# A change to a kernel

A Trainium2 kernel in raw Bass. Each change is traced through the code before it is run; then its result is given, and at the end why.

## The inputs

From the reference program:

~~~python
kernel_name = 'mk_adj_preln_d2_adj_r2_a67a7a'
_drawn_inputs = setup_inputs
def setup_inputs(seed: int=0):
    np.random.seed(seed)
    _w = jnp.asarray
    def _rec_inputs():
        import jax
        import jax.numpy as jnp
        _gk = jax.random.key(seed)
        x = -0.0005207 + 1.001 * jax.random.normal(jax.random.fold_in(_gk, 1), (4096, 128), jnp.float32)
        _a = jax.random.bernoulli(jax.random.fold_in(_gk, 2), 0.00390625, (4096, 4096))
        adj = _a.astype(jnp.int32)
        return (x, adj)
    x, adj = _rec_inputs()
    def _L0_gnn_setup():
        import jax, jax.numpy as jnp
        import numpy as np
        NEG_INF = -9000000000000000.0
        key = jax.random.key(seed)
        k1, k2, k3, k4 = jax.random.split(key, 4)
        N, F_IN, F_OUT = (4096, 128, 128)
        x = jax.random.normal(k1, (N, F_IN), dtype=jnp.float32)
        adj = jax.random.randint(k2, (N, N), 0, 2, dtype=jnp.int32)
        W = jax.random.normal(k3, (F_OUT, F_IN), dtype=jnp.float32) * (1.0 / np.sqrt(F_IN))
        a = jax.random.normal(k4, (2 * F_OUT,), dtype=jnp.float32) * (1.0 / np.sqrt(2 * F_OUT))
        return {'x': x, 'adj': adj, 'W': W, 'a': a}
    _L0_gnn_all = _L0_gnn_setup()
    _L0_gnn_in = {k: v for k, v in _L0_gnn_all.items() if k in ('W', 'a')}
    del _L0_gnn_all
    def _L1_gnn_setup():
        import jax, jax.numpy as jnp
        import numpy as np
        N = 4096
        IN_FEATS = 128
        OUT_FEATS = 128
        key = jax.random.key(seed)
        k_adj, k_x, k_att, k_w = jax.random.split(key, 4)
        adjacency = jax.random.randint(k_adj, (N, N), 0, 2, dtype=jnp.int32)
        inputs = jax.random.normal(k_x, (N, IN_FEATS), dtype=jnp.float32)
        attention_projection = jax.random.normal(k_att, (N, N), dtype=jnp.float32)
        W = jax.random.normal(k_w, (IN_FEATS, OUT_FEATS), dtype=jnp.float32) / np.sqrt(IN_FEATS)
        b = jnp.zeros((OUT_FEATS,), dtype=jnp.float32)
        return {'adjacency': adjacency, 'inputs': inputs, 'attention_projection': attention_projection, 'W': W, 'b': b}
    _L1_gnn_all = _L1_gnn_setup()
    _L1_gnn_in = {k: v for k, v in _L1_gnn_all.items() if k in ('W', 'b')}
    del _L1_gnn_all
    return {'x': x, 'adj': adj, 'L0_gnn_W': _L0_gnn_in['W'], 'L0_gnn_a': _L0_gnn_in['a'], 'L1_gnn_W': _L1_gnn_in['W'], 'L1_gnn_b': _L1_gnn_in['b']}
def setup_inputs(seed=0):
    import zlib
    import numpy as np
    out = dict(_drawn_inputs(seed))
    spreads = {'L1_gnn_b': (0.0, 0.553)}
    factors = {}
    for name, (base, spread) in spreads.items():
        noise = np.random.default_rng([zlib.crc32(name.encode()), seed]).standard_normal(out[name].shape)
        drawn = base * np.exp(spread * noise) if base else spread * noise
        out[name] = jnp.asarray(drawn.astype(out[name].dtype))
    for name, factor in factors.items():
        out[name] = (out[name] * factor).astype(out[name].dtype)
    return out
~~~

## The kernel

This version passes the check below. Parts that the changes do not touch are left out, as marked.

~~~python
from contextlib import ExitStack
import concourse.bass as bass
from concourse import mybir
ALU = mybir.AluOpType
ACT = mybir.ActivationFunctionType
F32 = mybir.dt.float32
F16 = mybir.dt.float16
F8 = mybir.dt.float8e4
U8 = mybir.dt.uint8
U32 = mybir.dt.uint32
I32 = mybir.dt.int32
AX_X = mybir.AxisListType.X
P = 128
N = 4096
F = 128
NJ = N // P
IG = 512
NG = N // IG
NB = IG // P
CJ = 4
NCH = NJ // CJ
HJ = 2
RAW = 4
CH = CJ * IG
SLOTS = 5
SPILL = NG - SLOTS
ONE = 0x38
SC = 4096.0
EPS = 1e-5
# ... lines 30 to 35 stand in the diff
    return bass.ds(start, size)
# ... lines 37 to 43 stand in the diff
        def ps(name):
            return ctx.enter_context(nc.psum_tensor(name, [P, 512], F32))
        def sem(name):
            return ctx.enter_context(nc.semaphore(name))
        M = sb("M", [P, SLOTS * NJ * IG], U8)
        raw = sb("raw", [P, RAW * HJ * IG], I32)
        key = sb("key", [P, 2 * CH], U8)
        pos = sb("pos", [P, 2 * CH], U8)
        neg = sb("neg", [P, 2 * CH], U8)
        s_row = sb("s_row", [P, N], F32)
        s_now = sb("s_now", [P, IG], F32)
        XAB = sb("XAB", [P, 2 * NJ * 2 * W], F16)
        XA = XAB[:, 0:NJ * 2 * W].rearrange("p (j k w) -> p j k w", k=2, w=W)
        XB = XAB[:, NJ * 2 * W:].rearrange("p (j k w) -> p j k w", k=2, w=W)
        h2 = sb("h2", [P, NJ * 2 * F], F16)
        x = sb("x", [P, NJ * F], F32)
        ident = sb("ident", [P, P], F32)
        ones = sb("ones", [P, P], F32)
        w0 = sb("w0", [P, F], F32)
        w0t = sb("w0t", [P, F], F32)
# ... lines 64 to 86 stand in the diff
        uT = sb("uT", [P, IG], F32)
        z = sb("z", [P, NB], F32)
        rv = sb("rv", [P, NB], F32)
        gst = sb("gst", [P, NB * 6], F32)
        gmv = sb("gmv", [P, NB * 2], F32)
        gve = sb("gve", [P, NB], F32)
# ... lines 93 to 129 stand in the diff
        neg_made = sem("neg_made")
        block_summed = sem("block_summed")
        xab_made = sem("xab_made")
        u_high = sem("u_high")
        u_low = sem("u_low")
        u_made = sem("u_made")
        dve_epi = sem("dve_epi")
        u_whole = sem("u_whole")
        u_turned = sem("u_turned")
        ut_here = sem("ut_here")
        att_made = sem("att_made")
        x1_made = sem("x1_made")
        var_made = sem("var_made")
        h2_made = sem("h2_made")
        agg_summed = sem("agg_summed")
        agg_here = sem("agg_here")
# ... lines 146 to 162 stand in the diff
        gmv3 = gmv[:, :].rearrange("p (j k) -> p j k", k=2)
        def back_of(g):
            w = NJ * IG
            if g < 2:
                return XAB[:, :].bitcast(U8)[:, g * w:(g + 1) * w]
            return s_row[:, :].bitcast(U8)
        block = ctx.enter_context(nc.Block())
        @block.sync
        def _(sp):
# ... lines 172 to 179 stand in the diff
                             adj_in[ds(g * P, P), h * HJ * IG:(h + 1) * HJ * IG]).then_inc(raw_here[b], 16)
            for h in range(RAW):
                load(0, h)
            sp.dma_start(w0t[:, :], w0t_in).then_inc(w_here, 16)
            sp.dma_start(w1[:, :], w1_in).then_inc(w_here, 16)
            sp.dma_start(b1[:, :], b1_in.partition_broadcast(P)).then_inc(w_here, 16)
            for h in range(RAW, 2 * NCH):
                sp.wait_ge(mask_made, h - RAW + 1)
                load(0, h)
            with sp.Fori(1, NG) as g:
                for h in range(2 * NCH):
                    sp.wait_ge(mask_made, g * 2 * NCH + (h - RAW + 1))
                    load(g, h)
            for g in range(NG):
                sp.wait_ge(o_made, (g + 1) * NB)
                w = IG
                i = (g + SPILL) % NG
                sp.dma_start(out[:, i * w:(i + 1) * w], x[:, i * w:(i + 1) * w]).then_inc(stored, 16)
            sp.wait_ge(stored, 16 * NG)
        @block.gpsimd
        def _(pool):
            p = nc.gpsimd
            p.memset(half[:, :], -0.5).then_inc(consts, 1)
            p.memset(ones[:, :], 1.0).then_inc(consts, 1)
            p.memset(lone[:, F:W], float(N)).then_inc(consts, 1)
            p.memset(ident[:, :], 0.0).then_inc(consts, 1)
            pool.wait_ge(consts, 4)
# ... lines 207 to 221 stand in the diff
                pool.dma_start(spill[:, g * w:(g + 1) * w], M[:, g * w:(g + 1) * w]).then_inc(spilled, 16)
            def deviations(g):
                pool.wait_ge(var_made, g + 1)
                p.tensor_scalar(gve[:, :], gmv3[:, :, 1], EPS, 1.0, ALU.add, ALU.mult).then_inc(pool_epi, 1)
                p.tensor_scalar(gnm[:, :], gmv3[:, :, 0], -SC, 0.0, ALU.mult, ALU.add).then_inc(devs_made, 1)
                pool.wait_ge(pool_epi, g + 1)
                p.tensor_tensor(grs[:, :], gve[:, :], half[:, 0:NB], ALU.pow).then_inc(devs_made, 1)
            for g in range(SPILL):
                spill_group(g)
                deviations(g)
            pool.wait_ge(spilled, 16 * SPILL)
            pool.wait_ge(neg_made, SPILL * NCH)
            p.memset(freed[:, 1:2], 0.0).then_inc(slot_free, SPILL)
            for g in range(SPILL, NG - 1):
                deviations(g)
            pool.wait_ge(block_summed, NG * NCH * NB)
            for g in range(SPILL):
                w = NJ * IG
                pool.dma_start(back_of(g), spill[:, g * w:(g + 1) * w]).then_inc(back, 16)
            deviations(NG - 1)
# ... lines 242 to 257 stand in the diff
                if c == 0:
                    act.wait_ge(row_now, g + 1)
                if not (isinstance(t, int) and t < 2):
                    act.wait_ge(neg_made, t - 1)
            def keys(c):
                o = (c % 2) * CH
                for k in range(KACT):
                    j = c * CJ + k
                    last = a(key[:, o + k * IG:o + (k + 1) * IG].bitcast(F8), s_now[:, :], ACT.Relu,
                             bias=bsj[:, j:j + 1], scale=BIG, saturate=False)
                last.then_inc(act_keys, 1)
            def masks(g, c):
                for k in range(2):
                    h = 2 * c + k
                    b = h % RAW
                    act.wait_ge(raw_here[b], 16 * (g * (2 * NCH // RAW) + h // RAW + 1))
                    a(M[:, ds((g % SLOTS) * (NJ * IG) + h * HJ * IG, HJ * IG)],
                      raw[:, b * HJ * IG:(b + 1) * HJ * IG],
                      ACT.Copy, scale=float(ONE)).then_inc(mask_made, 1)
            def high_parts(g):
                for b in range(NB):
                    act.wait_ge(block_summed, g * (NCH * NB) + ((NCH - 1) * NB + b + 1))
                    a(u[:, b * W:(b + 1) * W], acc[b][:, 0:W], ACT.Copy,
                      scale=Es[:, ds(g * NB + b, 1)]).then_inc(u_high, 1)
            def turned(g):
                act.wait_ge(u_turned, g + 1)
                a(uT[:, :], aux[2][:, :], ACT.Copy).then_inc(ut_here, 1)
            def centred(g):
                act.wait_ge(devs_made, 2 * g + 2)
                for b in range(NB):
                    last = a(tt[:, b * F:(b + 1) * F], x[:, ds(g * IG + b * F, F)], ACT.Relu,
                             bias=gnm[:, b:b + 1], scale=SC)
                last.then_inc(act_scaled, 1)
                act.wait_ge(act_scaled, g + 1)
                for b in range(NB):
# ... lines 293 to 326 stand in the diff
                for c in range(NCH):
                    keys_free(g, c, g * NCH + c)
                    masks(g, c)
                    keys(c)
                    if c == 1:
                        high_parts(g - 1)
                    if c == 3:
                        turned(g - 1)
                    if c == 7:
                        centred(g - 1)
            high_parts(NG - 1)
            turned(NG - 1)
            centred(NG - 1)
            for n in range(NG):
# ... lines 341 to 343 left out
                a(uT[:, :], aux[n % 2][:, :], ACT.Copy, scale=1.0 / SC).then_inc(agg_here, 1)
        @block.vector
        def _(dve):
            v = nc.vector
            x1_due = dve.alloc_register("x1_due")
            dve.reg_mov(x1_due, 1)
            stats_due = dve.alloc_register("stats_due")
            dve.reg_mov(stats_due, 3)
            n = [0]
            def step(ins):
                n[0] += 1
# ... lines 355 to 396 stand in the diff
                    j = c * CJ + k
# ... lines 398 to 432 stand in the diff
                dve.wait_ge(mask_made, t * 2 + 2)
                dve.wait_ge(act_keys, t + 1)
                if not (isinstance(t, int) and t < 2):
                    dve.wait_ge(block_summed, (t - 1) * NB)
                dve.wait_ge(keys_made, t + 1)
                v.tensor_tensor(pos[:, o:o + CH].bitcast(U32), m, key[:, o:o + CH].bitcast(U32),
                                ALU.bitwise_and).then_inc(pos_made, 1)
                dve.wait_ge(pos_made, t + 1)
                v.tensor_tensor(neg[:, o:o + CH].bitcast(U32), m, pos[:, o:o + CH].bitcast(U32),
                                ALU.bitwise_xor).then_inc(neg_made, 1)
            def gather(g):
                for b in range(NB):
                    dve.wait_ge(u_high, g * NB + b + 1)
                    ub = u[:, b * W:(b + 1) * W]
                    v.scalar_tensor_tensor(ub, acc[b][:, W:2 * W], Es[:, ds(g * NB + b, 1)], ub,
                                           ALU.mult, ALU.add).then_inc(u_low, 1)
                    dve.wait_ge(u_low, g * NB + b + 1)
                    v.scalar_tensor_tensor(ub, acc[b][:, 2 * W:3 * W], Es[:, ds(g * NB + (NJ + b), 1)], ub,
                                           ALU.mult, ALU.add).then_inc(u_made, 1)
            def complete(g):
# ... lines 453 to 456 left out
                for b in range(NB):
                    ub = u[:, b * W:(b + 1) * W]
                    last = v.scalar_tensor_tensor(ub, lone[:, :], z[:, b:b + 1], ub, ALU.mult, ALU.add)
# ... lines 460 to 462 left out
            def residual(g):
                dve.wait_ge(att_made, g + 1)
                dve.wait_ge(dve_epi, g * EPI + 2)
                for b in range(NB):
                    xb = x[:, ds(g * IG + b * F, F)]
                    last = v.scalar_tensor_tensor(xb, aux[3][:, b * F:(b + 1) * F], rv[:, b:b + 1], xb,
                                                  ALU.mult, ALU.add)
                last.then_inc(x1_made, 1)
                if isinstance(g, int):
# ... lines 472 to 474 left out
                for b in range(NB):
                    last = v.bn_stats(gst[:, b * 6:(b + 1) * 6], x[:, ds(g * IG + b * F, F)])
                last.then_inc(dve_epi, 1)
                if isinstance(g, int):
                    dve.wait_ge(dve_epi, g * EPI + 3)
                else:
                    wait_next(dve, dve_epi, stats_due, EPI)
                for b in range(NB):
                    last = v.bn_aggr(gmv[:, 2 * b:2 * b + 2], gst[:, b * 6:(b + 1) * 6])
                last.then_inc(var_made, 1)
            def low_normal(g):
                dve.wait_ge(act_high, g + 1)
                for b in range(NB):
                    last = v.scalar_tensor_tensor(h2[:, ds(g * 2 * IG + (2 * b + 1) * F, F)],
                                                  tt[:, b * F:(b + 1) * F], grs[:, b:b + 1],
# ... lines 490 to 505 stand in the diff
                    t = g * NCH + c
                    if c + 1 < NCH:
                        keys(g, c + 1, t + 1)
                    split(g, c, t)
                    if c == 0:
                        gather(g - 1)
                    if c == 1:
                        complete(g - 1)
                    if c == 5:
                        residual(g - 1)
                low_normal(g - 1)
            gather(NG - 1)
            complete(NG - 1)
            residual(NG - 1)
            low_normal(NG - 1)
            dve.wait_ge(w_here, 48)
            for n in range(NG):
                i = (n + SPILL) % NG
# ... lines 524 to 526 left out
                for b in range(NB):
                    v.tensor_tensor(tt[:, b * F:(b + 1) * F], acc[n % 2][:, b * F:(b + 1) * F], b1[:, :],
                                    ALU.add).then_inc(y_used, 1)
                for b in range(NB):
                    dve.wait_ge(y_used, n * NB + b + 1)
                    xb = x[:, i * IG + b * F:i * IG + (b + 1) * F]
                    v.scalar_tensor_tensor(xb, tt[:, b * F:(b + 1) * F], 0.0, xb, ALU.max,
                                           ALU.add).then_inc(o_made, 1)
        @block.tensor
        def _(pe):
            mm = nc.tensor.matmul
            chunks_due = pe.alloc_register("chunks_due")
# ... lines 539 to 594 stand in the diff
                        dn = neg[:, q:q + P].bitcast(F8)
                        mm(acc[b][:, 0:2 * W], dp, XA[:, j, :, :].rearrange("p k w -> p (k w)"),
                           start=first, stop=end, skip_group_check=True)
                        mm(acc[b][:, 2 * W:3 * W], dn, XB[:, j, 0, :], start=False, stop=False,
                           skip_group_check=True)
                        last = mm(acc[b][:, 2 * W:3 * W], dn, XB[:, j, 1, :], start=False, stop=end,
                                  skip_group_check=True)
                    last.then_inc(block_summed, 1)
            def turn(g):
                pe.wait_ge(u_whole, g + 1)
                for b in range(NB):
                    last = nc.tensor.transpose(aux[2][:, b * P:(b + 1) * P], u[:, b * W:b * W + F], ident[:, :])
                last.then_inc(u_turned, 1)
            def project(g):
                pe.wait_ge(ut_here, g + 1)
                for b in range(NB):
                    last = mm(aux[3][:, b * F:(b + 1) * F], uT[:, b * P:(b + 1) * P], w0t[:, :],
                              start=True, stop=True, skip_group_check=True)
# ... lines 613 to 625 stand in the diff
                    chunk(g, c, g * NCH + c)
                    if c == 1:
                        turn(g - 1)
                    if c == 3:
                        project(g - 1)
            def project_y(n):
                pe.wait_ge(agg_here, n + 1)
                if n >= 2:
                    pe.wait_ge(o_made, (n - 1) * NB)
                for b in range(NB):
                    last = mm(acc[n % 2][:, b * F:(b + 1) * F], uT[:, b * P:(b + 1) * P], w1[:, :],
                              start=True, stop=True, skip_group_check=True)
                last.then_inc(y_made, 1)
            for n in range(NG):
                i = (n + SPILL) % NG
# ... lines 641 to 644 left out
                for j in range(NJ):
                    if n == 0 and j % NB == 0:
                        pe.wait_ge(h2_made, j // NB + 1)
                    src = back_of(i) if i < SPILL else M[:, (i % SLOTS) * NJ * IG:(i % SLOTS + 1) * NJ * IG]
                    for k in range(2):
                        last = mm(aux[n % 2][:, :], h2[:, (2 * j + k) * F:(2 * j + k + 1) * F],
                                  src[:, j * IG:(j + 1) * IG].bitcast(F8),
                                  start=(j == 0 and k == 0), stop=(j == NJ - 1 and k == 1))
                    if n == 0 and j == 7:
                        turn(NG - 1)
                    if n == 0 and j == 15:
                        project(NG - 1)
# ... lines 657 to 659 left out
            project_y(NG - 1)
def kernel(x, adj, L0_gnn_W, L0_gnn_a, L1_gnn_W, L1_gnn_b):
# ... lines 662 to 666 left out
    x, adj, w0, a, w1, b1 = (np.asarray(t) for t in (x, adj, L0_gnn_W, L0_gnn_a, L1_gnn_W, L1_gnn_b))
    arrays = {
        "x_dram": flat(x.reshape(NJ, P, F).transpose(1, 0, 2)).reshape(P, NJ * F),
        "adj_dram": flat(adj.T.reshape(NJ, P, NG, IG).transpose(2, 1, 0, 3)).reshape(NG * P, NJ * IG),
        "w0_dram": flat(w0),
        "w0t_dram": flat(w0.T),
        "a_dram": flat(a.reshape(2, F).T),
        "w1_dram": flat(w1),
        "b1_dram": flat(b1),
    }
    nc = bacc.Bacc("TRN2", target_bir_lowering=False, num_devices=1)
    args = [nc.dram_tensor(k, t.shape, mybir.dt.from_np(t.dtype), kind="ExternalInput").ap()
# ... lines 679 to 685 stand in the diff
~~~

## The check

Each version is built for the chip and then run in the instruction-level simulator with its race detector on. The run must end, and the outputs must be finite and agree with the reference within bounds. A version can fail by a data race, a semaphore race, a deadlock, NaN or inf, wrong values, a read of memory that it has not written, or a refusal by the build. The simulator fills memory that was never written with NaN and refuses most reads of bytes that still belong to an earlier tile.

## Change 1, to the kernel above

~~~diff
--- before.py
+++ after.py
@@ -30,6 +30,7 @@
 W = F + 1
 XQ = 4
 QB = NJ // XQ
+HF = 4
 KACT = 1
 BIG = 2.0 ** 120
 def ds(start, size):
@@ -37,7 +38,7 @@
 def wait_next(eng, sem, level, step):
     eng.wait_ge(sem, level)
     eng.reg_add(level, level, step)
-def gat_sum_kernel(nc, x_in, adj_in, w0_in, w0t_in, a_in, w1_in, b1_in, out, spill):
+def gat_sum_kernel(nc, x_in, adj_in, w0_in, w0t_in, a_in, w1_in, b1_in, out, spill, s_dram):
     with ExitStack() as ctx:
         def sb(name, shape, dt):
             return ctx.enter_context(nc.sbuf_tensor(name, shape, dt))
@@ -64,23 +65,24 @@
         w1 = sb("w1", [P, F], F32)
         b1 = sb("b1", [P, F], F32)
         a2 = sb("a2", [P, 2], F32)
-        wa = sb("wa", [P, 2], F32)
-        wrow = sb("wrow", [P, P], F32)
+        wa = sb("wa", [P, 2 * F], F32)
         st = sb("st", [P, NJ * 6], F32)
         mv = sb("mv", [P, NJ * 2], F32)
         ve = sb("ve", [P, NJ], F32)
         rs = sb("rs", [P, NJ], F32)
+        rsc = sb("rsc", [P, NJ], F32)
         nm = sb("nm", [P, NJ], F32)
-        nr = sb("nr", [P, NJ], F32)
         half = sb("half", [P, QB], F32)
-        s_cols = sb("s_cols", [P, NJ, 2], F32)
+        s_raw = sb("s_raw", [P, 2 * NJ], F32)
+        s_cols = sb("s_cols", [P, 2 * NJ], F32)
+        s_turned = sb("s_turned", [NJ, P], F32)
         nsj = sb("nsj", [P, NJ], F32)
         smx = sb("smx", [P, 1], F32)
-        s1 = sb("s1", [1, 1], F32)
         S = sb("S", [P, 1], F32)
         bsj = sb("bsj", [P, NJ], F32)
         et = sb("et", [P, 3 * NJ], F32)
         Fs = sb("Fs", [P, 2 * NJ], F32)
+        Gs = sb("Gs", [P, 2 * NJ], F32)
         Es = sb("Es", [P, 2 * NJ], F32)
         lone = sb("lone", [P, W], F32)
         u = sb("u", [P, NB * W], F32)
@@ -93,37 +95,64 @@
         grs = sb("grs", [P, NB], F32)
         gnm = sb("gnm", [P, NB], F32)
         tt = sb("tt", [P, NB * F], F32)
-        hnb = M[:, (SLOTS - 1) * NJ * IG:SLOTS * NJ * IG].bitcast(F32)
-        hn = hnb
-        hT = M[:, (SLOTS - 2) * NJ * IG:(SLOTS - 1) * NJ * IG].bitcast(F32)
+        hc = M[:, (SLOTS - 1) * NJ * IG:SLOTS * NJ * IG].bitcast(F32)
+        work = M[:, (SLOTS - 2) * NJ * IG:(SLOTS - 1) * NJ * IG].bitcast(F32)
+        hf = work[:, 0:HF * IG]
+        hn4 = work[:, HF * IG:(HF + 1) * IG]
+        hsum = work[:, (HF + 1) * IG:(HF + 2) * IG]
+        products = work[:, (HF + 2) * IG:]
         acc = [ps(f"acc{b}") for b in range(NB)]
         aux = [ps(f"aux{b}") for b in range(4)]
         x_here = [sem(f"x_here{q}") for q in range(XQ)]
         w_here = sem("w_here")
         w0_here = sem("w0_here")
+        a_here = sem("a_here")
         raw_here = [sem(f"raw_here{b}") for b in range(RAW)]
         slot_free = sem("slot_free")
         mask_made = sem("mask_made")
         spilled = sem("spilled")
         back = sem("back")
         stored = sem("stored")
-        ident_zero = sem("ident_zero")
         ident_made = sem("ident_made")
+        consts = sem("consts")
         dve_pro = sem("dve_pro")
-        consts = sem("consts")
         pool_pro = sem("pool_pro")
+        a_spread = sem("a_spread")
+        wa_summed = sem("wa_summed")
+        wa_made = sem("wa_made")
+        stats_made = sem("stats_made")
         x_stats = sem("x_stats")
+        nm_made = sem("nm_made")
+        hc_made = sem("hc_made")
         x_devs = sem("x_devs")
-        ht_turned = sem("ht_turned")
-        ht_made = sem("ht_made")
-        exp_made = sem("exp_made")
+        scores_made = sem("scores_made")
+        si_made = sem("si_made")
+        si_turned = sem("si_turned")
+        s_turned_made = sem("s_turned_made")
+        row_summed = sem("row_summed")
+        row_sent = sem("row_sent")
+        row_here = sem("row_here")
+        sj_made = sem("sj_made")
+        smax_made = sem("smax_made")
+        smax_spread = sem("smax_spread")
+        less_max = sem("less_max")
+        f_made = sem("f_made")
+        g_made = sem("g_made")
+        f_cols = sem("f_cols")
+        hf_made = sem("hf_made")
+        xab_high = sem("xab_high")
+        hn4_made = sem("hn4_made")
+        hsum_made = sem("hsum_made")
+        lone_summed = sem("lone_summed")
+        lone_made = sem("lone_made")
+        e_args = sem("e_args")
+        e_made = sem("e_made")
         row_now = sem("row_now")
         act_keys = sem("act_keys")
         pool_epi = sem("pool_epi")
         devs_made = sem("devs_made")
         act_scaled = sem("act_scaled")
         act_high = sem("act_high")
-        hn_made = sem("hn_made")
         row_made = sem("row_made")
         keys_made = sem("keys_made")
         pos_made = sem("pos_made")
@@ -146,17 +175,6 @@
         y_made = sem("y_made")
         y_used = sem("y_used")
         o_made = sem("o_made")
-        var_pro = sem("var_pro")
-        wa_summed = sem("wa_summed")
-        cols_summed = sem("cols_summed")
-        smax_turned = sem("smax_turned")
-        smax_spread = sem("smax_spread")
-        row_summed = sem("row_summed")
-        f_made = sem("f_made")
-        xab_high = sem("xab_high")
-        lone_made = sem("lone_made")
-        lone_summed = sem("lone_summed")
-        PRO_MAX, PRO_BSJ, PRO_ONE, PRO_EXP, PRO_ES = 4, 5, 7, 9, 13
         EPI = 3
         freed = sb("freed", [P, 2], F32)
         mv3 = mv[:, :].rearrange("p (j k) -> p j k", k=2)
@@ -172,8 +190,6 @@
             for q in range(XQ):
                 w = QB * F
                 sp.dma_start(x[:, q * w:(q + 1) * w], x_in[:, q * w:(q + 1) * w]).then_inc(x_here[q], 16)
-            sp.dma_start(w0[:, :], w0_in).then_inc(w0_here, 16)
-            sp.dma_start(a2[:, :], a_in).then_inc(w0_here, 16)
             def load(g, h):
                 b = h % RAW
                 sp.dma_start(raw[:, b * HJ * IG:(b + 1) * HJ * IG],
@@ -207,15 +223,54 @@
             p.affine_select(out=ident[:, :], in_=ident[:, :], compare_op=ALU.not_equal, fill=1.0,
                             base=0, pattern=[[-1, P]], channel_multiplier=1).then_inc(ident_made, 1)
             p.memset(freed[:, 0:1], 0.0).then_inc(slot_free, SLOTS)
-            for q in range(XQ):
+            def x_deviations(q):
                 r = slice(q * QB, (q + 1) * QB)
                 pool.wait_ge(x_stats, q + 1)
                 p.tensor_scalar(ve[:, r], mv3[:, r, 1], EPS, 1.0, ALU.add, ALU.mult).then_inc(pool_pro, 1)
-                p.tensor_scalar(nm[:, r], mv3[:, r, 0], -1.0, 0.0, ALU.mult, ALU.add).then_inc(pool_pro, 1)
-                pool.wait_ge(pool_pro, 3 * q + 1)
-                p.tensor_tensor(rs[:, r], ve[:, r], half[:, :], ALU.pow).then_inc(pool_pro, 1)
-                pool.wait_ge(pool_pro, 3 * q + 3)
-                p.tensor_tensor(nr[:, r], nm[:, r], rs[:, r], ALU.mult).then_inc(x_devs, 1)
+                pool.wait_ge(pool_pro, q + 1)
+                p.tensor_tensor(rs[:, r], ve[:, r], half[:, :], ALU.pow).then_inc(x_devs, 1)
+            def four(t, c):
+                return t[:, c * IG:(c + 1) * IG].rearrange("p (b f) -> p b f", f=F)
+            def spread(t, o):
+                return t[:, o:o + NB].unsqueeze(2).to_broadcast([P, NB, F])
+            def sum_hn(c):
+                pool.wait_ge(hc_made, c + 1)
+                if c == 0:
+                    p.tensor_tensor(four(hsum, 0), four(hc, 0), spread(rs, 0), ALU.mult).then_inc(hsum_made, 1)
+                    return
+                pool.wait_ge(hsum_made, c)
+                p.tensor_tensor(four(hn4, 0), four(hc, c), spread(rs, c * NB), ALU.mult).then_inc(hn4_made, 1)
+                pool.wait_ge(hn4_made, c)
+                p.tensor_tensor(hsum, hsum, hn4, ALU.add).then_inc(hsum_made, 1)
+            def scaled_f(m):
+                c, k = divmod(m, 2)
+                if m >= HF:
+                    pool.wait_ge(xab_made, m - HF + 1)
+                p.tensor_tensor(four(hf, m % HF), four(hc, c), spread(Gs, k * NJ + c * NB),
+                                ALU.mult).then_inc(hf_made, 1)
+            x_deviations(0)
+            x_deviations(1)
+            pool.wait_ge(x_devs, 2)
+            sum_hn(0)
+            sum_hn(1)
+            x_deviations(2)
+            sum_hn(2)
+            x_deviations(3)
+            pool.wait_ge(x_devs, 4)
+            p.tensor_scalar(rsc[:, :], rs[:, :], SC, 0.0, ALU.mult, ALU.add).then_inc(pool_pro, 1)
+            sum_hn(3)
+            sum_hn(4)
+            pool.wait_ge(pool_pro, XQ + 1)
+            pool.wait_ge(f_made, 2)
+            p.tensor_tensor(Gs[:, :].rearrange("p (k j) -> p k j", k=2), Fs[:, :].rearrange("p (k j) -> p k j", k=2),
+                            rsc[:, :].unsqueeze(1).to_broadcast([P, 2, NJ]), ALU.mult).then_inc(g_made, 1)
+            pool.wait_ge(g_made, 1)
+            for m in range(HF):
+                scaled_f(m)
+            for c in range(5, NG):
+                sum_hn(c)
+            for m in range(HF, 2 * NCH):
+                scaled_f(m)
             def spill_group(g):
                 w = NJ * IG
                 pool.wait_ge(mask_made, (g + 1) * 2 * NCH)
@@ -242,16 +297,16 @@
         @block.scalar
         def _(act):
             a = nc.scalar.activation
+            act.dma_start(a2[:, :], a_in).then_inc(a_here, 16)
+            act.dma_start(w0[:, :], w0_in).then_inc(w0_here, 16)
+            act.wait_ge(wa_summed, 1)
+            a(wa[:, :], aux[3][:, 0:2 * F], ACT.Copy).then_inc(wa_made, 1)
             for q in range(XQ):
-                act.wait_ge(x_devs, q + 1)
+                act.wait_ge(nm_made, q + 1)
                 for j in range(q * QB, (q + 1) * QB):
-                    ins = a(hn[:, j * F:(j + 1) * F], x[:, j * F:(j + 1) * F], ACT.Relu,
-                            bias=nr[:, j:j + 1], scale=rs[:, j:j + 1])
+                    ins = a(hc[:, j * F:(j + 1) * F], x[:, j * F:(j + 1) * F], ACT.Relu, bias=nm[:, j:j + 1])
                     if j % NB == NB - 1:
-                        ins.then_inc(hn_made, 1)
-            def row(g):
-                act.wait_ge(row_summed, g + 1)
-                a(s_row[:, g * IG:(g + 1) * IG], aux[g % 2][:, :], ACT.Copy).then_inc(row_made, 1)
+                        ins.then_inc(hc_made, 1)
             def row_for_keys(g):
                 a(s_now[:, :], s_row[:, ds(g * IG, IG)], ACT.Copy).then_inc(row_now, 1)
             def keys_free(g, c, t):
@@ -293,34 +348,45 @@
                     last = a(h2[:, ds(g * 2 * IG + 2 * b * F, F)], tt[:, b * F:(b + 1) * F], ACT.Copy,
                              scale=grs[:, b:b + 1])
                 last.then_inc(act_high, 1)
-            def weighted(j):
-                for k, X in enumerate((XA, XB)):
-                    last = a(X[:, j, 0, 0:F], hn[:, j * F:(j + 1) * F], ACT.Copy,
-                             scale=Fs[:, k * NJ + j:k * NJ + j + 1])
-                last.then_inc(xab_high, 1)
-            row(0)
-            act.wait_ge(row_made, 1)
-            row_for_keys(0)
-            act.wait_ge(dve_pro, PRO_BSJ)
+            def high_of_f(m):
+                c, k = divmod(m, 2)
+                act.wait_ge(hf_made, m + 1)
+                a((XA, XB)[k][:, c * NB:(c + 1) * NB, 0, 0:F],
+                  hf[:, (m % HF) * IG:(m % HF + 1) * IG].rearrange("p (b f) -> p b f", f=F),
+                  ACT.Copy).then_inc(xab_high, 1)
+            act.wait_ge(si_turned, 1)
+            a(s_turned[0:NB, :], aux[1][0:NB, 0:P], ACT.Copy).then_inc(s_turned_made, 1)
+            masks(0, 0)
+            act.wait_ge(row_summed, 1)
+            a(s_row[:, 0:IG], aux[0][:, :], ACT.Copy).then_inc(row_made, 1)
+            a(s_now[:, :], aux[0][:, :], ACT.Copy).then_inc(row_now, 1)
+            act.wait_ge(sj_made, 2)
             keys_free(0, 0, 0)
             keys(0)
-            masks(0, 0)
-            act.wait_ge(dve_pro, PRO_EXP)
-            a(Fs[:, 0:NJ], et[:, 0:NJ], ACT.Exp).then_inc(exp_made, 1)
-            a(Fs[:, NJ:], et[:, 0:NJ], ACT.Exp, scale=0.2).then_inc(exp_made, 1)
-            act.wait_ge(f_made, 1)
+            act.wait_ge(less_max, 1)
+            a(Fs[:, 0:NJ], et[:, 0:NJ], ACT.Exp).then_inc(f_made, 1)
+            a(Fs[:, NJ:], et[:, 0:NJ], ACT.Exp, scale=0.2).then_inc(f_made, 1)
+            masks(0, 1)
             for c in range(NCH):
-                for k in range(CJ):
-                    weighted(c * CJ + k)
-                if c == 0:
-                    act.wait_ge(dve_pro, PRO_ES)
-                    a(Es[:, :], et[:, NJ:3 * NJ], ACT.Exp).then_inc(exp_made, 1)
-                if c >= 1:
-                    keys_free(0, c, c)
-                    masks(0, c)
-                    keys(c)
-                    row(c)
-            act.wait_ge(row_made, NG)
+                high_of_f(2 * c)
+                high_of_f(2 * c + 1)
+                if c + 2 < NCH:
+                    masks(0, c + 2)
+                if c + 1 < NCH:
+                    keys_free(0, c + 1, c + 1)
+                    keys(c + 1)
+                if c == 5:
+                    act.wait_ge(si_turned, 2)
+                    a(s_turned[:, :], aux[0][0:NJ, 0:P], ACT.Copy).then_inc(s_turned_made, 1)
+                    act.wait_ge(s_turned_made, 2)
+                    act.dma_start(s_dram.rearrange("(j p) -> j p", p=P), s_turned[:, :]).then_inc(row_sent, 16)
+                if c == 6:
+                    act.wait_ge(e_args, 1)
+                    a(Es[:, :], et[:, NJ:3 * NJ], ACT.Exp).then_inc(e_made, 1)
+                    act.wait_ge(row_sent, 16)
+                    act.dma_start(s_row[:, IG:], s_dram[IG:].partition_broadcast(P)).then_inc(row_here, 16)
+            act.wait_ge(row_here, 16)
+            act.wait_ge(e_made, 1)
             with act.Fori(1, NG) as g:
                 act.wait_ge(slot_free, g + 1)
                 row_for_keys(g)
@@ -355,42 +421,64 @@
                 ins.then_inc(dve_pro, 1)
             def settle():
                 dve.wait_ge(dve_pro, n[0])
-            dve.wait_ge(wa_summed, 1)
-            step(v.tensor_copy(wa[:, :], aux[3][:, 0:2]))
-            settle()
-            step(v.tensor_copy(wrow[:, :], wa[:, 0:1].to_broadcast([P, P])))
+            dve.wait_ge(a_here, 16)
+            for k in range(2):
+                v.tensor_copy(uT[:, k * F:(k + 1) * F], a2[:, k:k + 1].to_broadcast([P, F])).then_inc(a_spread, 1)
             def statistics(q):
+                r = slice(q * QB, (q + 1) * QB)
                 dve.wait_ge(x_here[q], 16)
                 for j in range(q * QB, (q + 1) * QB):
                     last = v.bn_stats(st[:, j * 6:(j + 1) * 6], x[:, j * F:(j + 1) * F])
-                last.then_inc(var_pro, 1)
-                dve.wait_ge(var_pro, q + 1)
+                last.then_inc(stats_made, 1)
+                dve.wait_ge(stats_made, q + 1)
                 for j in range(q * QB, (q + 1) * QB):
                     last = v.bn_aggr(mv[:, 2 * j:2 * j + 2], st[:, j * 6:(j + 1) * 6])
                 last.then_inc(x_stats, 1)
-            def transposed(g):
-                dve.wait_ge(ht_turned, g + 1)
-                v.tensor_copy(hT[:, g * IG:(g + 1) * IG], acc[g % 2][:, :]).then_inc(ht_made, 1)
-            for q in range(XQ - 1):
-                statistics(q)
-            transposed(0)
-            transposed(1)
-            statistics(XQ - 1)
-            for g in range(2, NG):
-                transposed(g)
-            dve.wait_ge(cols_summed, 1)
-            step(v.tensor_copy(s_cols[:, :, :].rearrange("p j k -> p (j k)"), aux[3][:, 64:64 + 2 * NJ]))
+                dve.wait_ge(x_stats, q + 1)
+                v.tensor_scalar(nm[:, r], mv3[:, r, 0], -1.0, None, ALU.mult).then_inc(nm_made, 1)
+            sums = [0]
+            def scores(k, j0, j1):
+                if sums[0]:
+                    dve.wait_ge(scores_made, sums[0])
+                sums[0] += 1
+                for j in range(j0, j1):
+                    last = v.tensor_tensor_reduce(
+                        out=products[:, j % QB * F:(j % QB + 1) * F], in0=hc[:, j * F:(j + 1) * F],
+                        in1=wa[:, k * F:(k + 1) * F], scale=1.0, scalar=0.0, op0=ALU.mult, op1=ALU.add,
+                        accum_out=s_raw[:, k * NJ + j:k * NJ + j + 1])
+                last.then_inc(scores_made, 1)
+            statistics(0)
+            statistics(1)
+            dve.wait_ge(wa_made, 1)
+            dve.wait_ge(hc_made, QB // NB)
+            scores(1, 0, QB)
+            statistics(2)
+            dve.wait_ge(hc_made, 2 * QB // NB)
+            scores(1, QB, 2 * QB)
+            statistics(3)
+            scores(0, 0, NB)
+            dve.wait_ge(scores_made, 3)
+            dve.wait_ge(x_devs, 1)
+            v.tensor_tensor(s_cols[:, 0:NB], s_raw[:, 0:NB], rs[:, 0:NB], ALU.mult).then_inc(si_made, 1)
+            for q in range(2, XQ):
+                dve.wait_ge(hc_made, (q + 1) * QB // NB)
+                scores(1, q * QB, (q + 1) * QB)
+            dve.wait_ge(scores_made, 5)
+            dve.wait_ge(x_devs, XQ)
+            sj = s_cols[:, NJ:2 * NJ]
+            step(v.tensor_tensor(sj, s_raw[:, NJ:2 * NJ], rs[:, :], ALU.mult))
             settle()
-            step(v.reduce_max(smx[:, :], s_cols[:, :, 1], AX_X))
-            assert n[0] == PRO_MAX
-            step(v.tensor_scalar(bsj[:, :], s_cols[:, :, 1], BIG, None, ALU.mult))
-            assert n[0] == PRO_BSJ
-            step(v.tensor_scalar(nsj[:, :], s_cols[:, :, 1], -1.0, None, ALU.mult))
-            dve.wait_ge(smax_turned, 1)
-            step(v.reduce_max(s1[:, :], aux[2][0:1, 0:P], AX_X))
-            assert n[0] == PRO_ONE
+            step(v.reduce_max(smx[:, :], sj, AX_X))
+            settle()
+            v.tensor_scalar(tt[:, 0:P], ident[:, :], smx[:, 0:1], None, ALU.mult).then_inc(smax_made, 1)
+            v.tensor_scalar(bsj[:, :], sj, BIG, None, ALU.mult).then_inc(sj_made, 1)
+            v.tensor_scalar(nsj[:, :], sj, -1.0, None, ALU.mult).then_inc(sj_made, 1)
+            dve.wait_ge(smax_spread, 1)
+            step(v.reduce_max(S[:, :], aux[2][:, 0:P], AX_X))
+            settle()
+            v.tensor_scalar(et[:, 0:NJ], sj, S[:, 0:1], None, ALU.subtract).then_inc(less_max, 1)
             dve.wait_ge(row_made, 1)
-            settle()
+            dve.wait_ge(sj_made, 2)
             def keys(g, c, t):
                 o = (c % 2) * CH
                 for k in range(KACT, CJ):
@@ -398,35 +486,13 @@
                     last = v.tensor_scalar(key[:, o + k * IG:o + (k + 1) * IG], s_row[:, ds(g * IG, IG)],
                                            nsj[:, j:j + 1], float(ONE), ALU.is_gt, ALU.mult)
                 last.then_inc(keys_made, 1)
-            keys(0, 0, 0)
-            dve.wait_ge(smax_spread, 1)
-            step(v.tensor_copy(S[:, 0:1], aux[2][:, P:P + 1]))
-            settle()
-            step(v.tensor_scalar(et[:, 0:NJ], s_cols[:, :, 1], S[:, 0:1], None, ALU.subtract))
-            assert n[0] == PRO_EXP
-            step(v.tensor_scalar(et[:, NJ:2 * NJ], s_cols[:, :, 0], S[:, 0:1], None, ALU.add))
-            settle()
-            step(v.scalar_tensor_tensor(tt[:, 0:NJ], et[:, NJ:2 * NJ], 0.2, et[:, NJ:2 * NJ], ALU.mult, ALU.max))
-            settle()
-            step(v.scalar_tensor_tensor(et[:, 2 * NJ:], et[:, NJ:2 * NJ], 0.2, tt[:, 0:NJ], ALU.mult, ALU.subtract))
-            settle()
-            step(v.tensor_tensor(et[:, NJ:2 * NJ], et[:, NJ:2 * NJ], tt[:, 0:NJ], ALU.subtract))
-            assert n[0] == PRO_ES
-            dve.wait_ge(exp_made, 2)
-            v.tensor_scalar(Fs[:, :], Fs[:, :], SC, None, ALU.mult).then_inc(f_made, 1)
-            dve.wait_ge(f_made, 1)
-            for k, X in enumerate((XA, XB)):
-                fk = Fs[:, k * NJ:(k + 1) * NJ]
-                v.tensor_copy(X[:, :, 0, F], fk).then_inc(f_made, 1)
-                dve.wait_ge(f_made, 2 + 2 * k)
-                v.tensor_tensor(X[:, :, 1, F], fk, X[:, :, 0, F], ALU.subtract).then_inc(f_made, 1)
-            def low_parts(j):
-                h = hn[:, j * F:(j + 1) * F]
-                dve.wait_ge(xab_high, j + 1)
-                for k, X in enumerate((XA, XB)):
-                    last = v.scalar_tensor_tensor(X[:, j, 1, 0:F], h, Fs[:, k * NJ + j:k * NJ + j + 1],
-                                                  X[:, j, 0, 0:F], ALU.mult, ALU.subtract)
-                last.then_inc(xab_made, 1)
+            def low_of_f(m):
+                c, k = divmod(m, 2)
+                X = (XA, XB)[k]
+                dve.wait_ge(xab_high, m + 1)
+                v.tensor_tensor(X[:, c * NB:(c + 1) * NB, 1, 0:F],
+                                hf[:, (m % HF) * IG:(m % HF + 1) * IG].rearrange("p (b f) -> p b f", f=F),
+                                X[:, c * NB:(c + 1) * NB, 0, 0:F], ALU.subtract).then_inc(xab_made, 1)
             def split(g, c, t):
                 o = (c % 2) * CH
                 m = M[:, ds((g % SLOTS) * (NJ * IG) + c * CH, CH)].bitcast(U32)
@@ -490,16 +556,44 @@
                                                   h2[:, ds(g * 2 * IG + 2 * b * F, F)],
                                                   ALU.mult, ALU.subtract)
                 last.then_inc(h2_made, 1)
+            keys(0, 0, 0)
+            dve.wait_ge(f_made, 2)
+            for k, X in enumerate((XA, XB)):
+                fk = Fs[:, k * NJ:(k + 1) * NJ]
+                v.tensor_scalar(X[:, :, 0, F], fk, SC, None, ALU.mult).then_inc(f_cols, 1)
+                dve.wait_ge(f_cols, 1 + 2 * k)
+                v.scalar_tensor_tensor(X[:, :, 1, F], fk, SC, X[:, :, 0, F], ALU.mult,
+                                       ALU.subtract).then_inc(f_cols, 1)
+            split(0, 0, 0)
+            done = NB
             for c in range(NCH):
-                if c >= 1:
-                    keys(0, c, c)
-                for k in range(CJ):
-                    low_parts(c * CJ + k)
-                split(0, c, c)
-            dve.wait_ge(lone_summed, 1)
-            v.tensor_reduce(lone[:, 0:F], aux[2][:, :].rearrange("p (b f) -> p f b", f=F), AX_X,
-                            ALU.add).then_inc(lone_made, 1)
-            dve.wait_ge(lone_made, 1)
+                low_of_f(2 * c)
+                low_of_f(2 * c + 1)
+                if c + 1 < NCH:
+                    keys(0, c + 1, c + 1)
+                    split(0, c + 1, c + 1)
+                if done < NJ:
+                    upto = min(NJ, done + 6)
+                    scores(0, done, upto)
+                    done = upto
+                    if done == NJ:
+                        dve.wait_ge(scores_made, sums[0])
+                        v.tensor_tensor(s_cols[:, NB:NJ], s_raw[:, NB:NJ], rs[:, NB:NJ], ALU.mult).then_inc(si_made, 1)
+                        dve.wait_ge(si_made, 2)
+                        step(v.tensor_scalar(et[:, NJ:2 * NJ], s_cols[:, 0:NJ], S[:, 0:1], None, ALU.add))
+                        settle()
+                        step(v.scalar_tensor_tensor(tt[:, 0:NJ], et[:, NJ:2 * NJ], 0.2, et[:, NJ:2 * NJ],
+                                                    ALU.mult, ALU.max))
+                        settle()
+                        step(v.scalar_tensor_tensor(et[:, 2 * NJ:], et[:, NJ:2 * NJ], 0.2, tt[:, 0:NJ],
+                                                    ALU.mult, ALU.subtract))
+                        settle()
+                        v.tensor_tensor(et[:, NJ:2 * NJ], et[:, NJ:2 * NJ], tt[:, 0:NJ],
+                                        ALU.subtract).then_inc(e_args, 1)
+                if c == 4:
+                    dve.wait_ge(lone_summed, 1)
+                    v.tensor_copy(lone[:, 0:F], aux[1][:, P:2 * P]).then_inc(lone_made, 1)
+            dve.wait_ge(row_here, 16)
             with dve.Fori(1, NG) as g:
                 keys(g, 0, g * NCH)
                 for c in range(NCH):
@@ -539,56 +633,38 @@
             pe.reg_mov(chunks_due, NCH + 1)
             banks_due = pe.alloc_register("banks_due")
             pe.reg_mov(banks_due, 1)
-            pe.wait_ge(w0_here, 32)
-            mm(aux[3][:, 0:2], w0[:, :], a2[:, :], start=True, stop=True).then_inc(wa_summed, 1)
-            def row(g):
-                if g >= 2:
-                    pe.wait_ge(row_made, g - 1)
-                mm(aux[g % 2][:, :], wrow[:, :], hT[:, g * IG:(g + 1) * IG], start=True,
-                   stop=True).then_inc(row_summed, 1)
-            def turn_x(g):
-                pe.wait_ge(hn_made, g + 1)
-                if g >= 2:
-                    pe.wait_ge(ht_made, g - 1)
-                for b in range(NB):
-                    j = g * NB + b
-                    last = nc.tensor.transpose(acc[g % 2][:, b * P:(b + 1) * P], hn[:, j * F:(j + 1) * F],
-                                               ident[:, :])
-                last.then_inc(ht_turned, 1)
-            def cols(g):
-                pe.wait_ge(ht_made, g + 1)
-                for b in range(NB):
-                    j = g * NB + b
-                    last = mm(aux[3][:, 64 + 2 * j:66 + 2 * j], hT[:, j * P:(j + 1) * P], wa[:, :],
-                              start=True, stop=True, skip_group_check=True)
-                return last
+            pe.wait_ge(a_spread, 2)
+            pe.wait_ge(w0_here, 16)
+            for k in range(2):
+                last = mm(aux[3][:, k * F:(k + 1) * F], uT[:, k * F:(k + 1) * F], w0[:, :], start=True, stop=True,
+                          skip_group_check=True)
+            last.then_inc(wa_summed, 1)
             pe.wait_ge(ident_made, 1)
-            turn_x(0)
-            pe.wait_ge(dve_pro, 2)
-            for g in range(1, NG):
-                turn_x(g)
-                cols(g - 1)
-            cols(NG - 1).then_inc(cols_summed, 1)
-            row(0)
-            pe.wait_ge(dve_pro, PRO_MAX)
-            nc.tensor.transpose(aux[2][0:1, 0:P], smx[:, :], ident[:, :]).then_inc(smax_turned, 1)
-            pe.wait_ge(dve_pro, PRO_ONE)
-            mm(aux[2][:, P:P + 1], ones[0:1, :], s1[0:1, 0:1], start=True, stop=True,
+            pe.wait_ge(si_made, 1)
+            nc.tensor.transpose(aux[1][0:NB, 0:P], s_cols[:, 0:NB], ident[:, :]).then_inc(si_turned, 1)
+            pe.wait_ge(s_turned_made, 1)
+            for b in range(NB):
+                last = mm(aux[0][:, b * P:(b + 1) * P], ident[0:NB, b:b + 1].to_broadcast([NB, P]),
+                          s_turned[0:NB, :], start=True, stop=True, skip_group_check=True)
+            last.then_inc(row_summed, 1)
+            pe.wait_ge(smax_made, 1)
+            mm(aux[2][:, 0:P], ones[:, :], tt[:, 0:P], start=True, stop=True,
                skip_group_check=True).then_inc(smax_spread, 1)
+            pe.wait_ge(f_cols, 4)
             def chunk(g, c, t):
                 o = (c % 2) * CH
                 if isinstance(t, int):
                     pe.wait_ge(neg_made, t + 1)
                 else:
                     wait_next(pe, neg_made, chunks_due, 1)
+                if isinstance(t, int):
+                    pe.wait_ge(xab_made, 2 * c + 2)
                 for b in range(NB):
                     if c == 0:
                         if not isinstance(t, int):
                             wait_next(pe, u_made, banks_due, 1)
                     for k in range(CJ):
                         j = c * CJ + k
-                        if isinstance(t, int) and b == 0:
-                            pe.wait_ge(xab_made, j + 1)
                         first, end = j == 0, j == NJ - 1
                         q = o + k * IG + b * P
                         dp = pos[:, q:q + P].bitcast(F8)
@@ -613,13 +689,16 @@
                 last.then_inc(att_made, 1)
             for c in range(NCH):
                 chunk(0, c, c)
-                if c + 1 < NG:
-                    row(c + 1)
-            pe.wait_ge(dve_pro, PRO_ES)
-            for g in range(NG):
-                last = mm(aux[2][:, :], ones[:, :], hn[:, g * IG:(g + 1) * IG], start=(g == 0),
-                          stop=(g == NG - 1))
-            last.then_inc(lone_summed, 1)
+                if c == 2:
+                    pe.wait_ge(hsum_made, NG)
+                    for b in range(NB):
+                        last = mm(aux[1][:, P:2 * P], ones[:, :], hsum[:, b * F:(b + 1) * F], start=(b == 0),
+                                  stop=(b == NB - 1), skip_group_check=True)
+                    last.then_inc(lone_summed, 1)
+                if c == 4:
+                    pe.wait_ge(si_made, 2)
+                    pe.wait_ge(row_now, 1)
+                    nc.tensor.transpose(aux[0][0:NJ, 0:P], s_cols[:, 0:NJ], ident[:, :]).then_inc(si_turned, 1)
             pe.wait_ge(w_here, 48)
             with pe.Fori(1, NG) as g:
                 for c in range(NCH):
@@ -679,7 +758,8 @@
             for k, t in arrays.items()]
     out = nc.dram_tensor("out_dram", (P, NJ * F), F32, kind="ExternalOutput").ap()
     spill = nc.dram_tensor("spill_dram", (P, SPILL * NJ * IG), U8, kind="Internal").ap()
-    gat_sum_kernel(nc, *args, out, spill)
+    s_dram = nc.dram_tensor("s_dram", (N,), F32, kind="Internal").ap()
+    gat_sum_kernel(nc, *args, out, spill, s_dram)
     r = run_bass_kernel_spmd(nc, [arrays], core_ids=[0])
     got = r.results[0]["out_dram"]
     return flat(got.reshape(P, NJ, F).transpose(1, 0, 2)).reshape(N, F)
~~~

### Trace

1. Hunks in order.
 - `HF = 4` and an `s_dram` argument.
 - Buffers: `wa` grows to `2 * F`; `rsc`, `s_raw`, `s_turned`, `Gs` are new; `wrow`, `nr`, `s1` go. M slots 3 and 4 become `work` (`hf`, `hn4`, `hsum`, `products`) and `hc`.
 - Semaphores are replaced by one per stage.
 - sync: the `w0`/`a2` loads move to the scalar queue.
 - gpsimd: `x_deviations`, `sum_hn`, `scaled_f`.
 - scalar: `wa`, `hc`, `high_of_f`, the row through `s_turned` and `s_dram`, masks two chunks ahead.
 - vector: `scores`, the max, `low_of_f`, late `s_i` work, `lone`.
 - tensor: banks aux0 to aux3 reused, prologue transposes and row matmuls removed.
 - host: Internal `s_dram`.

2. Space. Bytes per partition: M 81920, raw 16384, key/pos/neg 12288, s_row 16384, s_now 2048, XAB 33024, h2 16384, x 16384 give 194816. Six 512-byte matrices make 197888. Small buffers (wa 1024, st 768, s_turned 512, u 2064, uT 2048, tt 2048, and the rest) add about 11924, giving about 209812. The Trainium skill's SBUF page gives about 208 KiB usable, 212992. About 3 KiB remains, more than padding of some forty names to 32 bytes takes.

3. Views. `work` is 16384 bytes, 4096 fp32: `hf` 0..2047, `hn4` to 2559, `hsum` to 3071, `products` 3072..4095, eight blocks of 128. `j % QB` runs 0..7, so it fits; six-wide calls such as j=4..9 use distinct blocks. Masks reach slot 3 only at g=3, after the prologue's `hf`, `hc` and `hsum` readers, which Act follows through neg_made and block_summed.

4. wa. `uT[:, k * F:(k + 1) * F]` gets a2 column k broadcast; PE waits `a_spread` 2 and `w0_here` 16. The product is sum over p of a2[p,k]*w0[p,f], the same on every partition. This is the old `w0.T @ a2`, laid along the row. Act copies it after `wa_summed`. uT is next written by `turned(0)`, on Act, which has already waited for that matmul.

5. Statistics. `nm` follows `dve.wait_ge(x_stats, q + 1)`; Act waits `nm_made`, writes Relu(x - mean). Multiplying by positive `rs` later equals the old Relu. Pool: pool_pro reaches q+1 with one increment per quarter, then `rsc` makes 5, the awaited `XQ + 1`. `sum_hn(0..1)` uses rs quarter 0, (2..3) quarter 1, both under `x_devs` 2; (4) follows `x_devs` 4. Each add waits hn4_made c, each overwrite waits hsum_made c; the last increment is 8 = NG.

6. Scores. Calls 1 to 5 each wait on the preceding count, so `products` and `s_raw` are ordered. `scores(0, 0, NB)` is call 3 and DVE waits 3 before scaling; before sj it waits 5. In the late loop `done` goes 4, 10, 16, 22, 28, 32, finishing at c=4. hc_made 8 was already awaited.

7. Could DVE read `ident` too early in `tt = ident * smx`? DVE has no `ident_made` wait. It waits `x_devs` XQ, incremented by Pool instructions queued after `affine_select`. The GPSIMD page says completion needs all eight cores, and that each core starts instruction N+1 after finishing its share of N. A later Pool completion therefore implies the earlier one. This closes on the chip's order; it is the thinnest ordering in the change.

8. Max. ones.T @ diag(smx) puts every smx in each row; `reduce_max` gives S everywhere. DVE rewrites `tt[:, 0:NJ]` only after `smax_spread`.

9. Row. Transpose of `s_cols[:, 0:4]` to aux1[0:4,0:128]; Act copies it after `si_turned` 1. PE waits `s_turned_made`, then K=4 matmuls with the stationary operand `ident[0:4, b:b+1]` broadcast select row b. Four start flags in one bank are harmless because none accumulates afterwards. Is a step-0 stationary operand legal? Partitions come from dim 0 and the free step is an element step, so it is expressible; the FWL step range concerns non-fp32 only.

10. Banks. aux0 is rewritten by the second transpose after `row_now` 1, whose Act read follows the `row_made` read on a strict FIFO. aux1's `lone` columns follow `s_turned_made`; DVE reads after `lone_summed`. aux2 is read before `turn(0)`, which waits `u_whole`, a later DVE product. No two engines share a bank unsynchronised.

11. DRAM trip. Act waits `s_turned_made` 2, stores 32x128, waits `row_sent` 16, then loads `s_dram[IG:]` broadcast into `s_row[:, IG:]`. Index j*128+p matches. Act and DVE both wait `row_here` 16 before their loops; concurrent `keys(0, ...)` reads columns 0..511 only. Overwriting `s_turned` follows `row_summed`.

12. hf ring. `scaled_f(m)` for m >= 4 waits xab_made m-3, which is `low_of_f(m-4)`, itself after Act's read of that slot through xab_high. XA for k=0 and XB for k=1 match Gs's two halves. Column F is disjoint from 0:F, and PE waits f_cols 4. Chunk c waits xab_made 2c+2, exactly both parts.

13. Deadlock, first trips. Pool reaches `f_made` after sum_hn(4). Act reaches Exp after wa, hc, s_turned, masks(0,0), row copies, keys(0), less_max. DVE's less_max needs `smax_spread`, which PE issues after the row; PE's row needs Act's s_turned, before any later Act wait. Closed. DVE split(0,0) has mask_made 2 and act_keys 1.

14. Middle and last trips. DVE at c=4: split(0,5) waits mask_made 12, act_keys 6 and block_summed 16. Act has masks(0,6) and keys(5) done within its c=4; chunks 0..3 need only xab_made 8. PE after chunk 2 waits hsum_made 8; Pool runs sum_hn(5..7) before scaled_f(4), and those wait on nothing from PE. PE after chunk 4 waits si_made 2, signalled by DVE at c=4, before which DVE waits lone_summed from chunk 2. Act at c=5 waits si_turned 2 after having issued keys(6), so DVE's split(0,6) is not starved. At c=7 split is skipped, and chunk 7 needs xab_made 16. No cycle.

15. Removed waits. `dve.wait_ge(lone_made, 1)` is gone, while `complete(0)` reads lone. DVE afterwards waits keys_made from later DVE instructions in split(0,6), and DVE is strict FIFO, so the copy has landed. `act.wait_ge(row_made, NG)` is replaced by `row_here`. Es is read by DVE only after `u_high`, which Act raises after `e_made`; e_args follows settled steps on et.

16. Semaphore ownership: each new counter is incremented by one engine or one DMA, so no wait has alternative sources. `tensor_tensor_reduce` takes two SBUF inputs both at partition 0, with an fp32 output.

17. Weighing. No fault was found. The riskiest new access is DVE's read of `ident`, closed by `dve.wait_ge(x_devs, XQ)` with Pool's per-core order; next is the broadcast stationary operand and the build's view of `tensor_tensor_reduce`. The forecast is a pass, with a race report or a build refusal as the remaining risks.

Verdict before the run: it passes the check (chance of passing: 77 in 100).

### Result

The version passed the check.

## Why change 1 passed

A near version failed with a data race:

~~~text
RaceCondition: Single-core race (core 0)
WRITE(tt) without proper synchronization with prior op WRITE(tt) which is DVE instruction #37, but this WRITE is only synchronized with DVE instructions through #35.
Prior Instruction I-871 : DVE TENSOR_TENSOR_REDUCE wait:S[hc_made]>=2 out=[dt.float32@tt_set:[[512, 128], [1, 128]], dt.float32@s_raw_set+32:[[64, 128], [1, 1]]] in=[dt.float32@M_set+16384:[[20480, 128], [1, 128]], dt.float32@wa_set+128:[[256, 128], [1, 128]], 0, 1] isa_opcode=174 verify=True op_name=TENSOR_TENSOR_REDUCE rd1_en=True subdim=0 shape=CustomDveShape.TTSS imm2=0.0 row=1 perf_max=0 stateful=False 
[cut]
~~~

From that version to this one (the hunks that bear on the fault; 3 others are left out):

~~~diff
--- before.py
+++ after.py
@@ -101,4 +101,5 @@
         hn4 = work[:, HF * IG:(HF + 1) * IG]
         hsum = work[:, (HF + 1) * IG:(HF + 2) * IG]
+        products = work[:, (HF + 2) * IG:]
         acc = [ps(f"acc{b}") for b in range(NB)]
         aux = [ps(f"aux{b}") for b in range(4)]
@@ -436,8 +437,12 @@
                 dve.wait_ge(x_stats, q + 1)
                 v.tensor_scalar(nm[:, r], mv3[:, r, 0], -1.0, None, ALU.mult).then_inc(nm_made, 1)
+            sums = [0]
             def scores(k, j0, j1):
+                if sums[0]:
+                    dve.wait_ge(scores_made, sums[0])
+                sums[0] += 1
                 for j in range(j0, j1):
                     last = v.tensor_tensor_reduce(
-                        out=tt[:, j % NB * F:(j % NB + 1) * F], in0=hc[:, j * F:(j + 1) * F],
+                        out=products[:, j % QB * F:(j % QB + 1) * F], in0=hc[:, j * F:(j + 1) * F],
                         in1=wa[:, k * F:(k + 1) * F], scale=1.0, scalar=0.0, op0=ALU.mult, op1=ALU.add,
                         accum_out=s_raw[:, k * NJ + j:k * NJ + j + 1])
~~~

The easiest place to break was the discarded product output of `tensor_tensor_reduce`. Each `scores` call writes eight or fewer 128-column blocks, and a later call writes the same blocks again on the same engine. The near version wrote `out=tt[:, j % NB * F:(j % NB + 1) * F]`: four blocks for up to eight values of j, so j and j+4 of one call hit the same block with no wait between. Its message is that: WRITE(tt) against a prior WRITE(tt) by DVE instruction #37, with synchronisation only through #35. The prior instruction writes `tt` at offset 0 and `s_raw` at offset 32, which is `k * NJ + j` for k=1 and j=0, and waits `hc_made>=2`, so it is j=0 of `scores(1, 0, QB)`. The refused one is cut from the message; the next write of that block is j=4.

Here `products[:, j % QB * F:(j % QB + 1) * F]` gives every j of a call its own block, since no call spans more than eight. Between calls, `dve.wait_ge(scores_made, sums[0])` orders the reuse; `sums` counts the calls already issued.

The rule, from the message, is that two DVE writes to the same bytes need proper synchronization, here a semaphore wait, even on one queue. Three other hunks also differ and are not printed, so nothing is claimed of them.

The trace in hindsight. The forecast was right. Steps 3 and 6 decided it: distinct blocks within a call, a `scores_made` wait between calls.

Step 15 stands. Queue order alone would not do, since the Vector page says it does not make a same-engine read-after-write safe. The step rests on more: DVE waits `keys_made` from an instruction queued after the copy, and the message's "through #35" counts completions of the engine in order in the same way.

Step 7 stands too. PE's `ident_made` wait does not reach DVE before the `tt` product, so DVE's wait on `x_devs`, with each Pool core taking its instructions in order, is what orders the read of `ident`.

Step 14 is false in "before which DVE waits lone_summed from chunk 2": at c=4 the code signals `si_made` 2 first and waits `lone_summed` after it. No cycle follows from either order. Step 6 is loose in "Calls 1 to 5 each wait on the preceding count": the first call skips the wait through `if sums[0]:`, and has no earlier call to wait on. The run settles that the checker accepts both, and accepts the broadcast operand and `tensor_tensor_reduce`; the chip is not run.

To carry over. When a loop of DVE instructions writes a scratch output nobody reads, check that the block count covers every trip between two waits, and that each reuse waits for the previous call or follows an explicit drain.
